# A change to a kernel

A Trainium2 kernel in raw Bass. Each change is traced through the code before it is run; then its result is given, and at the end why.

## The inputs

From the reference program:

~~~python
kernel_name = 'mk_flamingo_gated_d1_seqx_r8_158b79'
~~~

The reference program's inputs, by name, type and shape:

~~~text
x: float32 [4, 256, 256]
ctx_512: float32 [4, 256, 64]
g_xattn: float32 [1]
g_ffn: float32 [1]
L0_xattn_W_k: float32 [64, 64]
L0_xattn_b_k: float32 [64]
L0_xattn_ln_gamma: float32 [256]
L0_xattn_ln_beta: float32 [256]
L0_ffn_gate_weight: float32 [16, 256]
L0_ffn_e_score_correction_bias: float32 [16]
L0_ffn_gate_w: float32 [16, 128, 256]
L0_ffn_up_w: float32 [16, 128, 256]
L0_ffn_down_w: float32 [16, 256, 128]
L0_ffn_sh_gate_w: float32 [256, 256]
L0_ffn_sh_up_w: float32 [256, 256]
L0_ffn_sh_down_w: float32 [256, 256]
~~~

## The kernel

This version passes the check below.

~~~python
from contextlib import ExitStack
import concourse.bass as bass
from concourse import mybir
F32 = mybir.dt.float32
F32R = mybir.dt.float32r
ALU = mybir.AluOpType
ACT = mybir.ActivationFunctionType
AX = mybir.AxisListType
P = 128
B, S, D = 4, 256, 256
CD = 64
E, FE = 16, 128
FS = 256
GROUPS, TOPK_GROUPS, TOPK = 4, 2, 4
ROUTED_SCALE = 2.5
NT = B * S // P
HALF = 4
HTOK = HALF * P
C = D // P
NSH = FS // P
NF = NSH + E
WCOL = 2 * C * P + D
GU = 2 * C * P
SIM_SCALE = float(D) ** -0.5
LN_EPS, SIM_EPS = 1e-5, 1e-6
PEN = float(2.0 ** 127)
OUT_OF_GROUP = -PEN / 2
WEIGHTED_LAST = (NSH, NSH + 1)
V_GAMMA, V_BETA, V_BIAS, V_GATES = 0, S, 2 * S, 2 * S + E
VROW = 2 * S + E + 2
def build(nc, x, ctxw, vecs, route_w, w_packed, out):
    x_v = x.rearrange("(t p) d -> p t d", p=P)
    out_v = out.rearrange("(t p) d -> p t d", p=P)
    w_v = w_packed.rearrange("n p c -> p n c")
    weight_rows = nc.dram_tensor("weight_rows", (2 * E, HTOK), F32, kind="Internal").ap()
    with ExitStack() as ctx:
        def sb(name, shape, dt=F32):
            return ctx.enter_context(nc.sbuf_tensor(name, shape, dt))
        def sem(name):
            return ctx.enter_context(nc.semaphore(name))
        bank = [ctx.enter_context(nc.psum_tensor(f"bank{i}", [P, 512], F32)) for i in range(8)]
        gate_ps, up_ps = bank[0:2], bank[2:4]
        acc_ps = [bank[4:6], bank[6:8]]
        kv_ps, kvT_ps = bank[4], [bank[5], bank[6], bank[5], bank[5]]
        lnT_ps = [bank[0], bank[1], bank[6], bank[7]]
        qT_ps = [bank[2], bank[3], bank[6], bank[7]]
        sim_ps = [bank[0], bank[1], bank[6], bank[7]]
        hT_ps = [bank[2], bank[3], bank[6], bank[7]]
        logitT_ps, logit_ps = [bank[4], bank[6]], [bank[5], bank[7]]
        first_row_ps = bank[6]
        fin_ps = [bank[4], bank[5], bank[0], bank[1]]
        ident = sb("ident", [P, P])
        before = sb("before", [P, GROUPS, GROUPS])
        zeros = sb("zeros", [P, HTOK], F32R)
        half_neg = sb("half_neg", [P, 2])
        vec = sb("vec", [P, VROW])
        gamma, beta = vec[:, V_GAMMA:V_GAMMA + S], vec[:, V_BETA:V_BETA + S]
        gamma_scaled = sb("gamma_scaled", [P, S])
        gates = sb("gates", [P, 2])
        cw = sb("cw", [CD + 1, B * S + CD])
        gw = sb("gw", [P, C, E])
        gw_parts = sb("gw_parts", [P, C, 2 * E], F32R)
        kv = sb("kv", [P, NT, CD])
        kvT = sb("kvT", [CD, B * S])
        xs = sb("xs", [P, NT, D])
        ln = sb("ln", [P, NT, D])
        lnT = sb("lnT", [P, B, C, S])
        qT = sb("qT", [CD, B, S])
        centred = sb("centred", [P, NT, S])
        logit = sb("logit", [P, NT, S])
        prob = sb("prob", [P, NT, S])
        x1 = sb("x1", [P, NT, D])
        hid = ln
        hT_hi = sb("hT_hi", [P, 2, C, HTOK], F32R)
        hT_lo = sb("hT_lo", [P, 2, C, HTOK], F32R)
        stats = sb("stats", [P, 3, NT, 6])
        meanvar = sb("meanvar", [P, 3, NT, 2])
        var_eps = sb("var_eps", [P, 3, NT])
        rstd = sb("rstd", [P, 3, NT])
        shift = sb("shift", [P, HALF])
        neg_max = sb("neg_max", [P, NT])
        exp_sum = sb("exp_sum", [P, NT])
        exp_rec = sb("exp_rec", [P, NT])
        attn_scale = sb("attn_scale", [P, NT])
        logitT = sb("logitT", [2 * E, 2, HTOK])
        route_logit = sb("route_logit", [P, 2, HALF, E])
        inv_score = sb("inv_score", [P, 2, HALF, E])
        score = sb("score", [P, NT, E])
        choice = sb("choice", [P, HALF, E])
        pairs = sb("pairs", [P, HALF * GROUPS, 6])
        gscore = sb("gscore", [P, HALF, GROUPS])
        beats = sb("beats", [P, HALF, GROUPS * GROUPS])
        ties = sb("ties", [P, HALF, GROUPS * GROUPS])
        rank = sb("rank", [P, HALF * GROUPS])
        masked = sb("masked", [P, HALF, E])
        top8 = sb("top8", [P, HALF, 8])
        replaced = sb("replaced", [P, HALF, E])
        picked = sb("picked", [P, HALF, E])
        pick_w = sb("pick_w", [P, HALF, E])
        w_sum = sb("w_sum", [P, HALF])
        w_rec = sb("w_rec", [P, HALF])
        w_tok = sb("w_tok", [P, 2, E, HALF])
        w_blk = sb("w_blk", [P, 2, E * HALF])
        w_raw = sb("w_raw", [P, NF, WCOL])
        w_hi, w_lo = sb("w_hi", [P, 2, WCOL], F32R), sb("w_lo", [P, 2, WCOL], F32R)
        w_row = sb("w_row", [P, 2, HTOK])
        silu_g = sb("silu_g", [P, 2, HTOK])
        weighted = sb("weighted", [P, 2, HTOK])
        act_f = sb("act_f", [P, 2, HTOK])
        act_hi, act_lo = sb("act_hi", [P, 2, HTOK], F32R), sb("act_lo", [P, 2, HTOK], F32R)
        ffnT = sb("ffnT", [P, 2, C, HTOK])
        x_in = [sem(f"x_in{b}") for b in range(B)]
        ctxw_in, vec_in, gw_in = sem("ctxw_in"), sem("vec_in"), sem("gw_in")
        w_in = [sem(f"w_in{i}") for i in range(2)]
        row_in = [sem(f"row_in{i}") for i in range(2)]
        rows_out = [sem(f"rows_out{c}") for c in range(2)]
        out_done = sem("out_done")
        ident_ready, consts_ready = sem("ident_ready"), sem("consts_ready")
        gates_ready, zeros_ready, warm_done = sem("gates_ready"), sem("zeros_ready"), sem("warm_done")
        kv_done, kvT_done = sem("kv_done"), sem("kvT_done")
        kv_ready, kvT_ready = sem("kv_ready"), sem("kvT_ready")
        dve_order = sem("dve_order")
        var_ready, rstd_ready = sem("var_ready"), sem("rstd_ready")
        def per_batch(name):
            return [sem(f"{name}{b}") for b in range(B)]
        ln_ready, lnT_done, lnT_ready = per_batch("ln_ready"), per_batch("lnT_done"), per_batch("lnT_ready")
        qT_done, qT_ready = per_batch("qT_done"), per_batch("qT_ready")
        sim_done, sim_read = per_batch("sim_done"), per_batch("sim_read")
        logits_ready, scale_ready, x1_ready = per_batch("logits_ready"), per_batch("scale_ready"), per_batch("x1_ready")
        max_ready, exp_ready = per_batch("max_ready"), per_batch("exp_ready")
        hid_ready, hT_done = per_batch("hid_ready"), per_batch("hT_done")
        hThi_ready, hTlo_ready = per_batch("hThi_ready"), per_batch("hTlo_ready")
        scaled_ready, gamma_ready, shift_ready = sem("scaled_ready"), sem("gamma_ready"), sem("shift_ready")
        gwhi_ready, gwlo_ready = sem("gwhi_ready"), sem("gwlo_ready")
        logitT_done, logitT_ready = sem("logitT_done"), sem("logitT_ready")
        logit_done, route_logit_ready, score_ready = sem("logit_done"), sem("route_logit_ready"), sem("score_ready")
        weights_ready, blk_ready, first_row_done = sem("weights_ready"), sem("blk_ready"), sem("first_row_done")
        hi_gu, hi_d = sem("hi_gu"), sem("hi_d")
        lo_gu, lo_d = sem("lo_gu"), sem("lo_d")
        gate_done, up_done, down_done = sem("gate_done"), sem("up_done"), sem("down_done")
        silu_done, weighted_done = sem("silu_done"), sem("weighted_done")
        act_done, acthi_done, actlo_done = sem("act_done"), sem("acthi_done"), sem("actlo_done")
        ffn0_ready, ffn1_ready = sem("ffn0_ready"), sem("ffn1_ready")
        fin_done, res_ready = sem("fin_done"), sem("res_ready")
        block = ctx.enter_context(nc.Block())
        def tiles(b):
            return (2 * b, 2 * b + 1)
        def batch_cols(b):
            return slice(b % 2 * S, (b % 2 + 1) * S)
        def spans(first):
            return (slice(0, S), slice(S, HTOK)) if first == 2 * NF - 1 else (slice(0, HTOK),)
        def summed(b):
            return NF if b < 2 else 2 * NF + 1
        def each_step(eng, step, between):
            def straight(first, last):
                for k in range(first, last):
                    step(k, k % 2, k)
                    for piece in between.get(k, ()):
                        piece()
            def loop(first, last):
                with eng.Fori(first // 2, last // 2) as j:
                    for s in range(2):
                        step(2 * j + s, s, first)
            straight(0, NF + 2)
            loop(NF + 2, 2 * NF - 2)
            straight(2 * NF - 2, 2 * NF)
        @block.sync
        def _(sp):
            def load_slice(n, par):
                sp.dma_start(w_raw[:, bass.ds(n, 1), :], w_v[:, bass.ds(n, 1), :]).then_inc(w_in[par], 16)
            def load_row(row, par):
                sp.dma_start(w_row[:, par, :], weight_rows[bass.ds(row, 1), :].partition_broadcast(P)
                             .rearrange("p o t -> p (o t)")).then_inc(row_in[par], 16)
            def write_rows(h):
                sp.wait_ge(blk_ready, h + 1)
                rows = weight_rows[h * E:(h + 1) * E, :].rearrange("(c n) (t q k) -> c q (n t) k", c=2, q=4, k=32)
                for c in range(2):
                    sp.dma_start(rows[c], w_blk[:, h, 32 * c:32 * c + 32]).then_inc(rows_out[c], 16)
            for b in range(B):
                sp.dma_start(xs[:, 2 * b:2 * b + 2, :], x_v[:, 2 * b:2 * b + 2, :]).then_inc(x_in[b], 16)
            ahead = 8
            for n in range(ahead):
                if n >= 2:
                    sp.wait_ge(w_in[n % 2], 16 * (n // 2))
                load_slice(n, n % 2)
            write_rows(0)
            sp.wait_ge(rows_out[0], 16)
            load_row(1, 1)
            sp.wait_ge(rows_out[1], 16)
            with sp.Fori(ahead // 2, NF // 2) as j:
                for s in range(2):
                    sp.wait_ge(w_in[s], 16 * j)
                    load_slice(2 * j + s, s)
                    sp.wait_ge(act_done, 2 * j + (s + 1 - ahead + NSH))
                    load_row(2 * j + (s + 2 - ahead), s)
            with sp.Fori(NF // 2, NF // 2 + (E - 2 - (NF - ahead)) // 2) as j:
                for s in range(2):
                    sp.wait_ge(act_done, 2 * j + (s + 1 - ahead + NSH))
                    load_row(2 * j + (s + 2 - ahead), s)
            write_rows(1)
            for c in range(2):
                sp.wait_ge(rows_out[c], 32)
            with sp.Fori(E // 2, E) as j:
                for s in range(2):
                    sp.wait_ge(act_done, 2 * j + (s - 1 + 2 * NSH))
                    load_row(2 * j + s, s)
            for b in range(B):
                sp.wait_ge(res_ready, b + 1)
                sp.dma_start(out_v[:, 2 * b:2 * b + 2, :], x1[:, 2 * b:2 * b + 2, :]).then_inc(out_done, 16)
            sp.wait_ge(out_done, 16 * B)
        @block.gpsimd
        def _(pool):
            nc.gpsimd.memset(half_neg[:], -0.5).then_inc(consts_ready, 1)
            nc.gpsimd.memset(ident[:], 0.0).then_inc(ident_ready, 1)
            pool.wait_ge(ident_ready, 1)
            nc.gpsimd.affine_select(out=ident[:], in_=ident[:], compare_op=ALU.not_equal, fill=1.0,
                                    base=0, pattern=[[-1, P]], channel_multiplier=1).then_inc(ident_ready, 1)
            nc.gpsimd.memset(before[:], 0.0).then_inc(consts_ready, 1)
            pool.wait_ge(consts_ready, 2)
            for g in range(GROUPS):
                nc.gpsimd.memset(before[:, g, g:g + 1], 0.5 - TOPK_GROUPS).then_inc(consts_ready, 1)
                if g >= 1:
                    nc.gpsimd.memset(before[:, g, 0:g], 1.0).then_inc(consts_ready, 1)
            roots = [0]
            def root(layer, b):
                roots[0] += 1
                pool.wait_ge(var_ready, roots[0])
                t = slice(2 * b, 2 * b + 2)
                nc.gpsimd.tensor_tensor(rstd[:, layer, t], var_eps[:, layer, t], half_neg[:], ALU.pow)\
                  .then_inc(rstd_ready, 1)
            def low(k, n, par, cols, high, done):
                pool.wait_ge(high, k + 1)
                nc.gpsimd.tensor_tensor(w_lo[:, par, cols], w_raw[:, bass.ds(n, 1), cols].rearrange("p o c -> p (o c)"),
                                        w_hi[:, par, cols].bitcast(F32), ALU.subtract).then_inc(done, 1)
            def low_gu(k, n, par):
                low(k, n, par, slice(0, GU), hi_gu, lo_gu)
            def low_d(k, n, par):
                low(k, n, par, slice(GU, WCOL), hi_d, lo_d)
            def step(k, par, first):
                base = 0 if first + 2 < NF else NF
                if first + 2 < 2 * NF:
                    low_gu(k + 2, k + (2 - base), par)
                base = 0 if first + 1 < NF else NF
                if first + 1 < 2 * NF:
                    low_d(k + 1, k + (1 - base), 1 - par)
            for b in range(B):
                root(0, b)
            pool.wait_ge(gwhi_ready, 1)
            nc.gpsimd.tensor_tensor(gw_parts[:, :, E:2 * E], gw[:], gw_parts[:, :, 0:E].bitcast(F32), ALU.subtract)\
              .then_inc(gwlo_ready, 1)
            low_gu(0, 0, 0)
            root(1, 0)
            root(1, 1)
            pool.wait_ge(scaled_ready, 1)
            nc.gpsimd.tensor_tensor(x1[:, 3, :], prob[:, 3, :], xs[:, 3, :], ALU.add).then_inc(x1_ready[1], 1)
            root(2, 0)
            root(2, 1)
            pool.wait_ge(hid_ready[1], 2)
            low_d(0, 0, 0)
            low_gu(1, 1, 1)
            root(1, 2)
            each_step(pool, step, {2: [lambda: root(1, 3)], 8: [lambda: root(2, 2)], 10: [lambda: root(2, 3)]})
        @block.scalar
        def _(act):
            act.dma_start(cw[:], ctxw).then_inc(ctxw_in, 16)
            act.dma_start(vec[:], vecs.partition_broadcast(P).rearrange("p o v -> p (o v)")).then_inc(vec_in, 16)
            act.dma_start(gw[:], route_w.rearrange("(c p) e -> p c e", p=P)).then_inc(gw_in, 16)
            def high(n, par, cols, done):
                nc.scalar.copy(w_hi[:, par, cols], w_raw[:, bass.ds(n, 1), cols].rearrange("p o c -> p (o c)"))\
                  .then_inc(done, 1)
            def high_gu(k, n, par, landed, free=True):
                if landed is not None:
                    act.wait_ge(w_in[par], landed)
                if free:
                    act.wait_ge(up_done, k - 1)
                high(n, par, slice(0, GU), hi_gu)
            def high_d(k, n, par, free=True):
                if free:
                    act.wait_ge(down_done, k - 1)
                high(n, par, slice(GU, WCOL), hi_d)
            def kvT_copy(b):
                act.wait_ge(kvT_done, b + 1)
                nc.scalar.copy(kvT[:, b * S:(b + 1) * S], kvT_ps[b][0:CD, batch_cols(b)]).then_inc(kvT_ready, 1)
            def kv_copy(h):
                act.wait_ge(kv_done, h + 1)
                nc.scalar.copy(kv[:, HALF * h:HALF * h + HALF, :].rearrange("p t d -> p (t d)"),
                               kv_ps[:, 0:HALF * CD]).then_inc(kv_ready, 1)
            def ln_copy(b):
                act.wait_ge(lnT_done[b], 1)
                nc.scalar.copy(lnT[:, b, :, :].rearrange("p c t -> p (c t)"), lnT_ps[b][:, :])\
                  .then_inc(lnT_ready[b], 1)
            def q_copy(b):
                act.wait_ge(qT_done[b], 1)
                nc.scalar.copy(qT[:, b, :], qT_ps[b][0:CD, 0:S]).then_inc(qT_ready[b], 1)
            def softmax_exp(b):
                act.wait_ge(max_ready[b], 1)
                for t in tiles(b):
                    nc.scalar.activation(prob[:, t, :], logit[:, t, :], ACT.Exp, bias=neg_max[:, t:t + 1],
                                         accum_out=exp_sum[:, t:t + 1]).then_inc(exp_ready[b], 1)
            def hidden_high(b):
                act.wait_ge(hT_done[b], 1)
                nc.scalar.copy(hT_hi[:, b // 2, :, b % 2 * S:(b % 2 + 1) * S],
                               hT_ps[b][:, :].rearrange("p (c t) -> p c t", c=C)).then_inc(hThi_ready[b], 1)
            def logitT_copy(h):
                act.wait_ge(logitT_done, h + 1)
                nc.scalar.copy(logitT[:, h, :], logitT_ps[h][0:2 * E, :]).then_inc(logitT_ready, 1)
            def logit_exp(h):
                act.wait_ge(route_logit_ready, h + 1)
                nc.scalar.activation(inv_score[:, h, :, :], route_logit[:, h, :, :], ACT.Exp, scale=-1.0)\
                  .then_inc(score_ready, 1)
            def step(k, par, first):
                act.wait_ge(gate_done, k + 1)
                if first >= 2:
                    act.wait_ge(act_done, k - 1)
                nc.scalar.activation(silu_g[:, par, :], gate_ps[par][:, :], ACT.Silu).then_inc(silu_done, 1)
                if first in table_change:
                    table_change[first]()
                base = 0 if first + 2 < NF else NF
                if first + 2 < 2 * NF:
                    high_gu(k + 2, k + (2 - base), par, None if base else 8 * (k + (2 - par)) + 16)
                base = 0 if first + 1 < NF else NF
                if first + 1 < 2 * NF:
                    high_d(k + 1, k + (1 - base), 1 - par, first >= 1)
            def ffn_copy(b):
                act.wait_ge(down_done, summed(b))
                nc.scalar.copy(ffnT[:, b // 2, 0, batch_cols(b)], acc_ps[b // 2][0][:, batch_cols(b)])\
                  .then_inc(ffn0_ready, 1)
            table_change = {6: lambda: (softmax_exp(2), softmax_exp(3)), 15: lambda: logit_exp(1)}
            kv_copy(0)
            kvT_copy(0)
            kvT_copy(1)
            act.wait_ge(vec_in, 16)
            nc.scalar.activation(gates[:], vec[:, V_GATES:V_GATES + 2], ACT.Tanh).then_inc(gates_ready, 1)
            nc.scalar.activation(gamma_scaled[:], gamma, ACT.Copy, scale=SIM_SCALE).then_inc(gamma_ready, 1)
            act.wait_ge(gw_in, 16)
            nc.scalar.copy(gw_parts[:, :, 0:E], gw[:]).then_inc(gwhi_ready, 1)
            ln_copy(0)
            ln_copy(1)
            q_copy(0)
            high_gu(0, 0, 0, 16, False)
            kv_copy(1)
            q_copy(1)
            kvT_copy(2)
            act.wait_ge(shift_ready, 1)
            for t in range(HALF, NT):
                nc.scalar.activation(ln[:, t, :], xs[:, t, :], ACT.Identity, scale=rstd[:, 0, t:t + 1],
                                     bias=shift[:, t - HALF:t - HALF + 1]).then_inc(ln_ready[t // 2], 1)
            softmax_exp(0)
            kvT_copy(3)
            ln_copy(2)
            ln_copy(3)
            softmax_exp(1)
            q_copy(2)
            q_copy(3)
            act.wait_ge(scale_ready[1], 1)
            nc.scalar.activation(prob[:, 3, :], prob[:, 3, :], ACT.Copy, scale=attn_scale[:, 3:4])\
              .then_inc(scaled_ready, 1)
            high_d(0, 0, 0, False)
            high_gu(1, 1, 1, 16, False)
            hidden_high(0)
            hidden_high(1)
            logitT_copy(0)
            logit_exp(0)
            each_step(act, step, {
                12: [lambda: hidden_high(2), lambda: hidden_high(3)],
                13: [lambda: logitT_copy(1)],
                NF: [lambda: ffn_copy(0), lambda: ffn_copy(1)],
            })
            ffn_copy(2)
            ffn_copy(3)
        @block.vector
        def _(dve):
            order = [0]
            def mark(ins):
                order[0] += 1
                ins.then_inc(dve_order, 1)
                return order[0]
            def link(ins):
                dve.wait_ge(dve_order, mark(ins))
            def mean_var(layer, b, source, scale2, eps):
                marks = [mark(nc.vector.bn_stats(stats[:, layer, t, :], source(t))) for t in tiles(b)]
                for t, stats_done in zip(tiles(b), marks):
                    dve.wait_ge(dve_order, stats_done)
                    ins = nc.vector.bn_aggr(meanvar[:, layer, t, :], stats[:, layer, t, :])
                link(ins)
                ts = slice(2 * b, 2 * b + 2)
                nc.vector.tensor_scalar(var_eps[:, layer, ts], meanvar[:, layer, ts, 1], scale2, eps,
                                        ALU.mult, ALU.add).then_inc(var_ready, 1)
            def normalise(layer, b, n_root, source, dst, ready):
                dve.wait_ge(rstd_ready, n_root)
                for t in tiles(b):
                    nc.vector.tensor_scalar(dst[:, t, :], source[:, t, :], meanvar[:, layer, t, 0:1],
                                            rstd[:, layer, t:t + 1], ALU.subtract, ALU.mult).then_inc(ready[b], 1)
            def x_stats(b):
                dve.wait_ge(x_in[b], 16)
                mean_var(0, b, lambda t: xs[:, t, :], 1.0, LN_EPS)
            def sim_of(b, t):
                return sim_ps[b][:, (t % 2) * S:(t % 2 + 1) * S]
            def sim_stats(b):
                dve.wait_ge(sim_done[b], 1)
                mean_var(1, b, lambda t: sim_of(b, t), SIM_SCALE ** 2, SIM_EPS)
            def sim_centre(b):
                for t in tiles(b):
                    nc.vector.scalar_tensor_tensor(centred[:, t, :], sim_of(b, t), meanvar[:, 1, t, 0:1], gamma_scaled[:],
                                                   ALU.subtract, ALU.mult).then_inc(sim_read[b], 1)
            def sim_logits(b, n_root):
                dve.wait_ge(rstd_ready, n_root)
                dve.wait_ge(sim_read[b], 2)
                for t in tiles(b):
                    ins = nc.vector.scalar_tensor_tensor(logit[:, t, :], centred[:, t, :], rstd[:, 1, t:t + 1], beta,
                                                         ALU.mult, ALU.add)
                link(ins)
                ts = slice(2 * b, 2 * b + 2)
                nc.vector.tensor_reduce(neg_max[:, ts], logit[:, ts, :], AX.X, ALU.max, negate=True)\
                  .then_inc(max_ready[b], 1)
            def attention_scale(b):
                ts = slice(2 * b, 2 * b + 2)
                dve.wait_ge(exp_ready[b], 2)
                link(nc.vector.reciprocal(exp_rec[:, ts], exp_sum[:, ts]))
                nc.vector.tensor_scalar(attn_scale[:, ts], exp_rec[:, ts], gates[:, 0:1], None, ALU.mult)\
                  .then_inc(scale_ready[b], 1)
            def residual(b, ts=None):
                dve.wait_ge(scale_ready[b], 1)
                for t in ts or tiles(b):
                    nc.vector.scalar_tensor_tensor(x1[:, t, :], prob[:, t, :], attn_scale[:, t:t + 1], xs[:, t, :],
                                                   ALU.mult, ALU.add).then_inc(x1_ready[b], 1)
            def x1_stats(b):
                dve.wait_ge(x1_ready[b], 2)
                mean_var(2, b, lambda t: x1[:, t, :], 1.0, LN_EPS)
            def hidden_low(b):
                dve.wait_ge(hThi_ready[b], 1)
                cols = slice(b % 2 * S, (b % 2 + 1) * S)
                nc.vector.tensor_tensor(hT_lo[:, b // 2, :, cols], hT_ps[b][:, :].rearrange("p (c t) -> p c t", c=C),
                                        hT_hi[:, b // 2, :, cols].bitcast(F32), ALU.subtract)\
                  .then_inc(hTlo_ready[b], 1)
            def step(k, par, first):
                dve.wait_ge(silu_done, k + 1)
                gated = silu_g
                late = first in WEIGHTED_LAST
                if not late and not (first < NSH or NF <= first < NF + NSH):
                    routed = k + (1 - NSH if first < NF else 1 - 2 * NSH)
                    dve.wait_ge(row_in[par], 8 * (routed - (1 - par)))
                    nc.vector.tensor_tensor(weighted[:, par, :], silu_g[:, par, :], w_row[:, par, :], ALU.mult)\
                      .then_inc(weighted_done, 1)
                    dve.wait_ge(weighted_done, routed - len(WEIGHTED_LAST))
                    gated = weighted
                dve.wait_ge(up_done, k + 1)
                if first >= 2:
                    dve.wait_ge(actlo_done, k - 1)
                if first >= 2:
                    dve.wait_ge(down_done, k - 1)
                if not late:
                    for toks in spans(first):
                        nc.vector.tensor_tensor(act_hi[:, par, toks], up_ps[par][:, toks], gated[:, par, toks],
                                                ALU.mult).then_inc(acthi_done, 1)
                for toks in spans(first):
                    ins = nc.vector.tensor_tensor(act_f[:, par, toks], up_ps[par][:, toks], gated[:, par, toks],
                                                  ALU.mult)
                    if not late:
                        ins.then_inc(act_done, 1)
                if late:
                    link(ins)
                    if first == NSH:
                        dve.wait_ge(first_row_done, 1)
                        row = first_row_ps[:, :]
                    else:
                        dve.wait_ge(row_in[par], 16)
                        row = w_row[:, par, :]
                    ins = nc.vector.tensor_tensor(act_f[:, par, :], act_f[:, par, :], row, ALU.mult)
                    ins.then_inc(act_done, 1)
                    dve.wait_ge(act_done, k + 1)
                    nc.vector.tensor_copy(act_hi[:, par, :], act_f[:, par, :]).then_inc(acthi_done, 1)
                for s, toks in enumerate(spans(first)):
                    dve.wait_ge(acthi_done, k + (s + 1))
                    dve.wait_ge(act_done, k + (s + 1))
                    nc.vector.tensor_tensor(act_lo[:, par, toks], act_f[:, par, toks],
                                            act_hi[:, par, toks].bitcast(F32), ALU.subtract).then_inc(actlo_done, 1)
            member = choice[:].rearrange("p t (g m) -> p (t g) m", g=GROUPS)
            def add_logits(h):
                dve.wait_ge(logit_done, h + 1)
                both = logit_ps[h][:, 0:HALF * 2 * E].rearrange("p (t r e) -> p t e r", r=2, e=E)
                nc.vector.tensor_reduce(route_logit[:, h, :, :], both, AX.X, ALU.add).then_inc(route_logit_ready, 1)
            def score_groups(h):
                dve.wait_ge(score_ready, h + 1)
                bias = vec[:, V_BIAS:V_BIAS + E].unsqueeze(1).to_broadcast([P, HALF, E])
                link(nc.vector.tensor_scalar(inv_score[:, h], inv_score[:, h], 1.0, None, ALU.add))
                link(nc.vector.reciprocal(score[:, HALF * h:HALF * h + HALF, :], inv_score[:, h]))
                link(nc.vector.tensor_tensor(choice[:], score[:, HALF * h:HALF * h + HALF, :], bias, ALU.add))
                nc.vector.tensor_tensor(pairs[:, :, 0:3], member[:, :, 0:3], member[:, :, 1:4], ALU.add)
                nc.vector.tensor_tensor(pairs[:, :, 3:5], member[:, :, 0:2], member[:, :, 2:4], ALU.add)
                link(nc.vector.tensor_tensor(pairs[:, :, 5:6], member[:, :, 0:1], member[:, :, 3:4], ALU.add))
                link(nc.vector.tensor_reduce(gscore[:].rearrange("p t g -> p (t g)"), pairs[:], AX.X, ALU.max))
            def rank_groups():
                def grid(a):
                    return a.rearrange("p t (g h) -> p t g h", g=GROUPS)
                other = gscore[:].unsqueeze(2).to_broadcast([P, HALF, GROUPS, GROUPS])
                own = gscore[:].unsqueeze(3).to_broadcast([P, HALF, GROUPS, GROUPS])
                nc.vector.tensor_tensor(grid(beats[:]), other, own, ALU.is_gt)
                link(nc.vector.tensor_tensor(grid(ties[:]), other, own, ALU.is_equal))
                earlier = before[:].rearrange("p g h -> p (g h)").unsqueeze(1).to_broadcast([P, HALF, GROUPS * GROUPS])
                link(nc.vector.tensor_tensor(ties[:], ties[:], earlier, ALU.mult))
                link(nc.vector.tensor_tensor(beats[:], beats[:], ties[:], ALU.add))
                link(nc.vector.tensor_reduce(rank[:], beats[:].rearrange("p t (g h) -> p (t g) h", g=GROUPS),
                                             AX.X, ALU.add))
            def mask_groups():
                link(nc.vector.scalar_tensor_tensor(masked[:].rearrange("p t (g m) -> p (t g) m", g=GROUPS),
                                                    rank[:].unsqueeze(2).to_broadcast([P, HALF * GROUPS, E // GROUPS]),
                                                    -PEN, member, ALU.mult, ALU.min))
                for t in range(HALF):
                    ins = nc.vector.max(top8[:, t, :], masked[:, t, :])
                link(ins)
                link(nc.vector.memset(top8[:, :, TOPK:8], OUT_OF_GROUP))
                for t in range(HALF):
                    ins = nc.vector.match_replace(replaced[:, t, :], top8[:, t, :], masked[:, t, :], OUT_OF_GROUP)
                link(ins)
            def pick_experts(h):
                link(nc.vector.tensor_tensor(picked[:], masked[:], replaced[:], ALU.not_equal))
                link(nc.vector.tensor_tensor(pick_w[:], picked[:], score[:, HALF * h:HALF * h + HALF, :], ALU.mult))
                link(nc.vector.tensor_reduce(w_sum[:], pick_w[:], AX.X, ALU.add))
                link(nc.vector.tensor_scalar(w_sum[:], w_sum[:], 1.0 / ROUTED_SCALE, 1e-20 / ROUTED_SCALE,
                                             ALU.mult, ALU.add))
                link(nc.vector.reciprocal(w_rec[:], w_sum[:]))
                ins = nc.vector.tensor_tensor(w_tok[:, h, :, :].rearrange("p e t -> p t e"), pick_w[:],
                                              w_rec[:].unsqueeze(2).to_broadcast([P, HALF, E]), ALU.mult)
                ins.then_inc(weights_ready, 1)
                dve.wait_ge(weights_ready, h + 1)
                nc.vector.transpose(w_blk[:, h, :], w_tok[:, h, :, :].rearrange("p e t -> p (e t)"))\
                  .then_inc(blk_ready, 1)
            def ffn_copy(b):
                dve.wait_ge(down_done, summed(b))
                nc.vector.tensor_copy(ffnT[:, b // 2, 1, batch_cols(b)], acc_ps[b // 2][1][:, batch_cols(b)])\
                  .then_inc(ffn1_ready, 1)
            def result(b):
                dve.wait_ge(fin_done, b + 1)
                own = x1[:, 2 * b:2 * b + 2, :].rearrange("p t d -> p (t d)")
                nc.vector.scalar_tensor_tensor(own, fin_ps[b][:, :], gates[:, 1:2], own, ALU.mult, ALU.add)\
                  .then_inc(res_ready, 1)
            nc.vector.memset(zeros[:].bitcast(F32), 0.0).then_inc(zeros_ready, 1)
            x_stats(0)
            x_stats(1)
            normalise(0, 0, 1, xs, ln, ln_ready)
            normalise(0, 1, 2, xs, ln, ln_ready)
            x_stats(2)
            x_stats(3)
            dve.wait_ge(gamma_ready, 1)
            sim_stats(0)
            dve.wait_ge(rstd_ready, 4)
            nc.vector.scalar_tensor_tensor(shift[:], meanvar[:, 0, HALF:NT, 0], -1.0, rstd[:, 0, HALF:NT],
                                           ALU.mult, ALU.mult).then_inc(shift_ready, 1)
            sim_centre(0)
            sim_logits(0, 5)
            sim_stats(1)
            sim_centre(1)
            sim_logits(1, 6)
            dve.wait_ge(gates_ready, 1)
            attention_scale(0)
            residual(0)
            attention_scale(1)
            x1_stats(0)
            residual(1, (2,))
            x1_stats(1)
            normalise(2, 0, 7, x1, hid, hid_ready)
            normalise(2, 1, 8, x1, hid, hid_ready)
            hidden_low(0)
            hidden_low(1)
            sim_stats(2)
            sim_centre(2)
            dve.wait_ge(consts_ready, 2 + 2 * GROUPS - 1)
            add_logits(0)
            score_groups(0)
            each_step(dve, step, {
                0: [rank_groups, mask_groups],
                1: [lambda: pick_experts(0)],
                2: [lambda: sim_stats(3), lambda: sim_centre(3)],
                4: [lambda: sim_logits(2, 9)],
                5: [lambda: sim_logits(3, 10)],
                7: [lambda: attention_scale(2), lambda: residual(2)],
                8: [lambda: x1_stats(2)],
                9: [lambda: attention_scale(3), lambda: residual(3)],
                10: [lambda: x1_stats(3)],
                11: [lambda: normalise(2, 2, 11, x1, hid, hid_ready), lambda: normalise(2, 3, 12, x1, hid, hid_ready)],
                12: [lambda: hidden_low(2), lambda: hidden_low(3)],
                14: [lambda: add_logits(1)],
                15: [lambda: score_groups(1), rank_groups],
                16: [mask_groups],
                17: [lambda: pick_experts(1)],
                NF: [lambda: ffn_copy(0), lambda: ffn_copy(1)],
                NF + 1: [lambda: result(0), lambda: result(1)],
            })
            ffn_copy(2)
            ffn_copy(3)
            result(2)
            result(3)
        @block.tensor
        def _(pe):
            wk = cw[:, B * S:B * S + CD]
            def project(h):
                for t in range(HALF):
                    positions = slice((HALF * h + t) * P, (HALF * h + t + 1) * P)
                    last = nc.tensor.matmul(kv_ps[:, t * CD:(t + 1) * CD], cw[:, positions], wk,
                                            start=True, stop=True)
                last.then_inc(kv_done, 1)
            def project_transposed(b):
                nc.tensor.matmul(kvT_ps[b][0:CD, batch_cols(b)], wk, cw[:, b * S:(b + 1) * S], start=True, stop=True)\
                  .then_inc(kvT_done, 1)
            def transposes(b, dst, source, ready, done):
                for i, t in enumerate(tiles(b)):
                    pe.wait_ge(ready[b], i + 1)
                    for c in range(C):
                        last = nc.tensor.transpose(dst[b][:, c * S + i * P:c * S + (i + 1) * P],
                                                   source[:, t, c * P:(c + 1) * P], ident[:])
                last.then_inc(done[b], 1)
            def query(b):
                pe.wait_ge(lnT_ready[b], 1)
                pe.wait_ge(kv_ready, b // 2 + 1)
                for c in range(C):
                    last = nc.tensor.matmul(qT_ps[b][0:CD, 0:S], kv[:, 2 * b + c, :], lnT[:, b, c, :],
                                            start=(c == 0), stop=(c == C - 1))
                last.then_inc(qT_done[b], 1)
            def similarity(b):
                pe.wait_ge(qT_ready[b], 1)
                pe.wait_ge(kvT_ready, b + 1)
                for i in range(2):
                    last = nc.tensor.matmul(sim_ps[b][:, i * S:(i + 1) * S], qT[:, b, i * P:(i + 1) * P],
                                            kvT[:, b * S:(b + 1) * S], start=True, stop=True)
                last.then_inc(sim_done[b], 1)
            def hidden(b):
                pe.wait_ge(sim_read[b], 2)
                transposes(b, hT_ps, hid, hid_ready, hT_done)
            def route(h):
                for b in (2 * h, 2 * h + 1):
                    pe.wait_ge(hThi_ready[b], 1)
                pe.wait_ge(gwlo_ready, 1)
                pe.wait_ge(kv_ready, 2)
                pe.wait_ge(kvT_ready, B)
                if h == 1:
                    pe.wait_ge(hTlo_ready[2], 1)
                    pe.wait_ge(hTlo_ready[3], 1)
                moving = [(c, m) for m in (hT_hi, hT_lo) for c in range(C)]
                for i, (c, m) in enumerate(moving):
                    if i == C:
                        for b in (2 * h, 2 * h + 1):
                            pe.wait_ge(hTlo_ready[b], 1)
                    last = nc.tensor.matmul(logitT_ps[h][0:2 * E, :], gw_parts[:, c, :], m[:, h, c, :],
                                            start=(i == 0), stop=(i == len(moving) - 1))
                last.then_inc(logitT_done, 1)
            def route_back(h):
                pe.wait_ge(logitT_ready, h + 1)
                for t in range(HALF):
                    last = nc.tensor.transpose(logit_ps[h][:, t * 2 * E:(t + 1) * 2 * E],
                                               logitT[:, h, t * P:(t + 1) * P], ident[0:2 * E, 0:2 * E])
                last.then_inc(logit_done, 1)
            def first_row():
                pe.wait_ge(weights_ready, 1)
                pe.wait_ge(sim_read[2], 2)
                for t in range(HALF):
                    last = nc.tensor.transpose(first_row_ps[:, t * P:(t + 1) * P],
                                               w_tok[:, 0, 0, t:t + 1].to_broadcast([P, P]), ident[:])
                last.then_inc(first_row_done, 1)
            def product(k, dst, w0, moving, par, midway=None):
                parts = [(w_hi, c, m) for c in range(C) for m in moving[c]]
                parts += [(w_lo, c, moving[c][0]) for c in range(C)]
                for i, (w, c, m) in enumerate(parts):
                    if midway is not None and i == len(parts) // 2:
                        midway()
                    if w is w_lo:
                        pe.wait_ge(lo_gu, k + 1)
                    last = nc.tensor.matmul(dst, w[:, par, w0 + c * P:w0 + (c + 1) * P], m, start=i == 0,
                                            stop=i == len(parts) - 1, skip_group_check=True)
                return last
            def first_gate(b):
                pe.wait_ge(hi_gu, 1)
                pe.wait_ge(lo_gu, 1)
                pe.wait_ge(hThi_ready[b], 1)
                for i, (w, m) in enumerate(((w_hi, hT_hi), (w_lo, hT_hi), (w_hi, hT_lo))):
                    if m is hT_lo:
                        pe.wait_ge(hTlo_ready[b], 1)
                    for c in range(C):
                        last = nc.tensor.matmul(gate_ps[0][:, batch_cols(b)], w[:, 0, c * P:(c + 1) * P],
                                                m[:, 0, c, batch_cols(b)], start=i == c == 0,
                                                stop=i == 2 and c == C - 1, skip_group_check=True)
                return last
            def gate_up(k, par, half, first):
                pe.wait_ge(hi_gu, k + 1)
                moving = [(hT_hi[:, half, c, :], hT_lo[:, half, c, :]) for c in range(C)]
                if first >= 2:
                    pe.wait_ge(silu_done, k - 1)
                if first == 0:
                    first_gate(1).then_inc(gate_done, 1)
                    route_back(0)
                else:
                    midway = first_row if first == NSH + 1 else None
                    product(k, gate_ps[par][:, :], 0, moving, par, midway).then_inc(gate_done, 1)
                if first >= 2:
                    pe.wait_ge(act_done, k - 1)
                product(k, up_ps[par][:, :], C * P, moving, par).then_inc(up_done, 1)
            def down(k, par, half, start, token_spans=spans(0)):
                pe.wait_ge(hi_d, k + 1)
                pe.wait_ge(lo_d, k + 1)
                for s, toks in enumerate(token_spans):
                    pe.wait_ge(acthi_done, k + (s + 1))
                    for i, (w, m) in enumerate(((w_hi, act_hi), (w_lo, act_hi), (w_hi, act_lo))):
                        if m is act_lo:
                            pe.wait_ge(actlo_done, k + (s + 1))
                        for c in range(C):
                            cols = slice(GU + c * P, GU + (c + 1) * P)
                            last = nc.tensor.matmul(acc_ps[half][c][:, toks], w[:, par, cols], m[:, par, toks],
                                                    start=start and i == 0, stop=i == 2, skip_group_check=True)
                    last.then_inc(down_done, 1)
            def step(k, par, first):
                gate_up(k, par, int(first >= NF), first)
                if first == 1:
                    pe.wait_ge(score_ready, 1)
                if first == NF + 1:
                    pe.wait_ge(score_ready, 2)
                if first >= 1:
                    down(k - 1, 1 - par, int(first - 1 >= NF), first - 1 in (0, NF))
            def finish(b):
                copied = 2 if b < 2 else b + 1
                pe.wait_ge(ffn0_ready, copied)
                pe.wait_ge(ffn1_ready, copied)
                if b >= 2:
                    pe.wait_ge(silu_done, 2 * NF - 3 + b)
                for i in range(2):
                    for c in range(C):
                        tok = slice((b % 2 * 2 + i) * P, (b % 2 * 2 + i + 1) * P)
                        last = nc.tensor.transpose(fin_ps[b][:, i * D + c * P:i * D + (c + 1) * P],
                                                   ffnT[:, b // 2, c, tok], ident[:])
                last.then_inc(fin_done, 1)
            def keep_warm(n, spare):
                for i in range(n):
                    last = nc.tensor.matmul(spare[:, :], zeros[:, 0:P], zeros[:], start=True, stop=True)
                last.then_inc(warm_done, 1)
            pe.wait_ge(zeros_ready, 1)
            keep_warm(10, bank[7])
            pe.wait_ge(ctxw_in, 16)
            project(0)
            project_transposed(0)
            project_transposed(1)
            keep_warm(3, bank[7])
            pe.wait_ge(ident_ready, 2)
            transposes(0, lnT_ps, ln, ln_ready, lnT_done)
            transposes(1, lnT_ps, ln, ln_ready, lnT_done)
            keep_warm(2, bank[7])
            query(0)
            pe.wait_ge(kv_ready, 1)
            project(1)
            similarity(0)
            query(1)
            pe.wait_ge(kvT_ready, 2)
            project_transposed(2)
            similarity(1)
            keep_warm(4, bank[7])
            pe.wait_ge(kvT_ready, 3)
            project_transposed(3)
            for b in (2, 3):
                transposes(b, lnT_ps, ln, ln_ready, lnT_done)
            for b in (2, 3):
                query(b)
            for b in (2, 3):
                similarity(b)
            keep_warm(6, bank[5])
            hidden(0)
            hidden(1)
            first_gate(0)
            route(0)
            each_step(pe, step, {
                12: [lambda: hidden(2), lambda: hidden(3)],
                13: [lambda: route(1)],
                14: [lambda: route_back(1)],
                NF + 1: [lambda: finish(0), lambda: finish(1)],
            })
            down(2 * NF - 1, 1, 1, False, spans(2 * NF - 1))
            finish(2)
            finish(3)
def kernel(x, ctx_512, g_xattn, g_ffn, L0_xattn_W_k, L0_xattn_b_k, L0_xattn_ln_gamma, L0_xattn_ln_beta,
           L0_ffn_gate_weight, L0_ffn_e_score_correction_bias, L0_ffn_gate_w, L0_ffn_up_w, L0_ffn_down_w,
           L0_ffn_sh_gate_w, L0_ffn_sh_up_w, L0_ffn_sh_down_w):
    import numpy as np
    import concourse.bacc as bacc
    from concourse.bass_utils import run_bass_kernel_spmd as run
    def arr(a):
        return np.asarray(a)
    def slices(gate, up, down):
        n = gate.shape[0]
        parts = [w.transpose(0, 2, 1).reshape(n, C, P, P).transpose(0, 2, 1, 3).reshape(n, P, C * P)
                 for w in (gate, up)]
        return np.concatenate(parts + [down.transpose(0, 2, 1)], axis=2)
    tokens = B * S
    ctxT = arr(ctx_512).reshape(tokens, CD).T
    ones = np.ones((1, tokens), np.float32)
    wk = np.concatenate([arr(L0_xattn_W_k).T, arr(L0_xattn_b_k).reshape(1, CD)], axis=0)
    sh = slices(arr(L0_ffn_sh_gate_w).reshape(NSH, P, D), arr(L0_ffn_sh_up_w).reshape(NSH, P, D),
                arr(L0_ffn_sh_down_w).reshape(D, NSH, P).transpose(1, 0, 2))
    arrays = {
        "x_in": arr(x).reshape(tokens, D),
        "ctxw_in": np.concatenate([np.concatenate([ctxT, ones], axis=0), wk], axis=1),
        "vecs_in": np.concatenate([arr(a).reshape(-1) for a in (
            L0_xattn_ln_gamma, L0_xattn_ln_beta, L0_ffn_e_score_correction_bias, g_xattn, g_ffn)]).reshape(1, -1),
        "route_in": arr(L0_ffn_gate_weight).T,
        "w_in": np.concatenate([sh, slices(arr(L0_ffn_gate_w), arr(L0_ffn_up_w), arr(L0_ffn_down_w))], axis=0),
    }
    arrays = {k: np.ascontiguousarray(v) for k, v in arrays.items()}
    nc = bacc.Bacc("TRN2", target_bir_lowering=False, num_devices=1)
    args = [nc.dram_tensor(k, v.shape, F32, kind="ExternalInput").ap() for k, v in arrays.items()]
    out = nc.dram_tensor("out", (tokens, D), F32, kind="ExternalOutput").ap()
    build(nc, *args, out)
    r = run(nc, [arrays], core_ids=[0])
    return r.results[0]["out"].reshape(B, S, D)
~~~

## The check

Each version is built for the chip and then run in the instruction-level simulator with its race detector on. The run must end, and the outputs must be finite and agree with the reference within bounds. A version can fail by a data race, a semaphore race, a deadlock, NaN or inf, wrong values, a read of memory that it has not written, or a refusal by the build. The simulator fills memory that was never written with NaN and refuses most reads of bytes that still belong to an earlier tile. The race detector takes semaphore waits and drains, with what follows from them, as order. Queue order serves between TensorE's matmuls and transposes, except in the row-tile case below; on another engine it does not order a compute instruction's write after an earlier compute instruction's read, whatever the distance. It also counts as data races, when nothing orders them, two engines on one PSUM bank and 32-partition quadrant, reads included; two matmuls from different row tiles of one tiling mode into one bank and quadrant; and two Pool instructions in which different Q7 cores both read or both write the same 16 partitions, the cores being counted from each operand's start partition. A wait on an engine's compute instruction covers its earlier compute instructions. Most reads of SBUF or PSUM bytes last written under another tensor's name are refused, padding included.

## Change 1, to the kernel above

~~~diff
--- before.py
+++ after.py
@@ -104,9 +104,7 @@
         w_raw = sb("w_raw", [P, NF, WCOL])
         w_hi, w_lo = sb("w_hi", [P, 2, WCOL], F32R), sb("w_lo", [P, 2, WCOL], F32R)
         w_row = sb("w_row", [P, 2, HTOK])
-        silu_g = sb("silu_g", [P, 2, HTOK])
         weighted = sb("weighted", [P, 2, HTOK])
-        act_f = sb("act_f", [P, 2, HTOK])
         act_hi, act_lo = sb("act_hi", [P, 2, HTOK], F32R), sb("act_lo", [P, 2, HTOK], F32R)
         ffnT = sb("ffnT", [P, 2, C, HTOK])
         x_in = [sem(f"x_in{b}") for b in range(B)]
@@ -310,9 +308,7 @@
                   .then_inc(score_ready, 1)
             def step(k, par, first):
                 act.wait_ge(gate_done, k + 1)
-                if first >= 2:
-                    act.wait_ge(act_done, k - 1)
-                nc.scalar.activation(silu_g[:, par, :], gate_ps[par][:, :], ACT.Silu).then_inc(silu_done, 1)
+                nc.scalar.activation(gate_ps[par][:, :], gate_ps[par][:, :], ACT.Silu).then_inc(silu_done, 1)
                 if first in table_change:
                     table_change[first]()
                 base = 0 if first + 2 < NF else NF
@@ -435,26 +431,24 @@
                   .then_inc(hTlo_ready[b], 1)
             def step(k, par, first):
                 dve.wait_ge(silu_done, k + 1)
-                gated = silu_g
+                gated = gate_ps[par][:, :]
                 late = first in WEIGHTED_LAST
                 if not late and not (first < NSH or NF <= first < NF + NSH):
                     routed = k + (1 - NSH if first < NF else 1 - 2 * NSH)
                     dve.wait_ge(row_in[par], 8 * (routed - (1 - par)))
-                    nc.vector.tensor_tensor(weighted[:, par, :], silu_g[:, par, :], w_row[:, par, :], ALU.mult)\
+                    nc.vector.tensor_tensor(weighted[:, par, :], gated, w_row[:, par, :], ALU.mult)\
                       .then_inc(weighted_done, 1)
                     dve.wait_ge(weighted_done, routed - len(WEIGHTED_LAST))
-                    gated = weighted
+                    gated = weighted[:, par, :]
                 dve.wait_ge(up_done, k + 1)
-                if first >= 2:
-                    dve.wait_ge(actlo_done, k - 1)
                 if first >= 2:
                     dve.wait_ge(down_done, k - 1)
                 if not late:
                     for toks in spans(first):
-                        nc.vector.tensor_tensor(act_hi[:, par, toks], up_ps[par][:, toks], gated[:, par, toks],
+                        nc.vector.tensor_tensor(act_hi[:, par, toks], up_ps[par][:, toks], gated[:, toks],
                                                 ALU.mult).then_inc(acthi_done, 1)
                 for toks in spans(first):
-                    ins = nc.vector.tensor_tensor(act_f[:, par, toks], up_ps[par][:, toks], gated[:, par, toks],
+                    ins = nc.vector.tensor_tensor(up_ps[par][:, toks], up_ps[par][:, toks], gated[:, toks],
                                                   ALU.mult)
                     if not late:
                         ins.then_inc(act_done, 1)
@@ -466,14 +460,14 @@
                     else:
                         dve.wait_ge(row_in[par], 16)
                         row = w_row[:, par, :]
-                    ins = nc.vector.tensor_tensor(act_f[:, par, :], act_f[:, par, :], row, ALU.mult)
+                    ins = nc.vector.tensor_tensor(up_ps[par][:, :], up_ps[par][:, :], row, ALU.mult)
                     ins.then_inc(act_done, 1)
                     dve.wait_ge(act_done, k + 1)
-                    nc.vector.tensor_copy(act_hi[:, par, :], act_f[:, par, :]).then_inc(acthi_done, 1)
+                    nc.vector.tensor_copy(act_hi[:, par, :], up_ps[par][:, :]).then_inc(acthi_done, 1)
                 for s, toks in enumerate(spans(first)):
                     dve.wait_ge(acthi_done, k + (s + 1))
                     dve.wait_ge(act_done, k + (s + 1))
-                    nc.vector.tensor_tensor(act_lo[:, par, toks], act_f[:, par, toks],
+                    nc.vector.tensor_tensor(act_lo[:, par, toks], up_ps[par][:, toks],
                                             act_hi[:, par, toks].bitcast(F32), ALU.subtract).then_inc(actlo_done, 1)
             member = choice[:].rearrange("p t (g m) -> p (t g) m", g=GROUPS)
             def add_logits(h):
@@ -684,7 +678,7 @@
                 pe.wait_ge(hi_gu, k + 1)
                 moving = [(hT_hi[:, half, c, :], hT_lo[:, half, c, :]) for c in range(C)]
                 if first >= 2:
-                    pe.wait_ge(silu_done, k - 1)
+                    pe.wait_ge(act_done, k - 1)
                 if first == 0:
                     first_gate(1).then_inc(gate_done, 1)
                     route_back(0)
@@ -692,7 +686,7 @@
                     midway = first_row if first == NSH + 1 else None
                     product(k, gate_ps[par][:, :], 0, moving, par, midway).then_inc(gate_done, 1)
                 if first >= 2:
-                    pe.wait_ge(act_done, k - 1)
+                    pe.wait_ge(actlo_done, k - 1)
                 product(k, up_ps[par][:, :], C * P, moving, par).then_inc(up_done, 1)
             def down(k, par, half, start, token_spans=spans(0)):
                 pe.wait_ge(hi_d, k + 1)
@@ -720,7 +714,7 @@
                 pe.wait_ge(ffn0_ready, copied)
                 pe.wait_ge(ffn1_ready, copied)
                 if b >= 2:
-                    pe.wait_ge(silu_done, 2 * NF - 3 + b)
+                    pe.wait_ge(act_done, 2 * NF - 3 + b + b % 2)
                 for i in range(2):
                     for c in range(C):
                         tok = slice((b % 2 * 2 + i) * P, (b % 2 * 2 + i + 1) * P)
~~~

### Trace

1. Hunks in order.
   - Allocation: `silu_g` and `act_f` go; each held 2 x 512 fp32 per partition.
   - ACT `step`: Silu now writes `gate_ps[par]` (bank 0 or 1) in place, and the wait `act_done >= k - 1` is gone.
   - DVE `step`, first part: `gated` is `gate_ps[par][:, :]` or `weighted[:, par, :]`, and the wait `actlo_done >= k - 1` is gone. The fp32 product goes to `up_ps[par]` (bank 2 or 3) instead of `act_f`.
   - DVE `step`, late part: the row multiply, the copy to `act_hi` and the subtraction use `up_ps[par]`.
   - PE `gate_up`: the gate guard becomes `act_done >= k - 1`, and the up guard becomes `actlo_done >= k - 1`.
   - PE `finish`: the guard for b >= 2 becomes `act_done >= 2 * NF - 3 + b + b % 2`.

2. Are the removed names still used? `silu_g` had one writer (Silu) and DVE readers, all rewritten. `act_f` likewise. `gated[:, toks]` has two dimensions in both cases, which matches `gate_ps[par][:, :]` and `weighted[:, par, :]`. SBUF use only shrinks.

3. Can PE overwrite a gate bank that is still needed? NF = 2 + 16 = 18. At k=2, par=0, PE waits for `act_done >= 1`. Step 0 raises `act_done` on the product that reads `gate_ps[0]`, after the `act_hi` product has read it. At k=9, `act_done >= 8` covers step 7. In a routed step the `weighted` product comes before the increment, and a wait on an engine's compute instruction covers its earlier compute instructions. At k=35 the wait is 34, which means steps 0 to 33. In late steps the increment sits on the row multiply, after the gate read. The gate bank is guarded against PE.

4. Is the up bank guarded? At k=2, `actlo_done >= 1` means step 0's subtraction, the last reader of `up_ps[0]`, has finished. At k=20 it is 19, which is step 18. The last step alone has two spans, so no earlier count shifts. PE is held correctly.

5. What replaces ACT's `act_done` wait? Silu for k waits for `gate_done >= k + 1`. PE raises that after its own wait `act_done >= k - 1`, so ACT follows the DVE reads of step k-2. At k=0 and 1, the sim and lnT uses of banks 0 and 1 precede `hidden`. DVE read `sim_ps[0]` and `sim_ps[1]` before `sim_read`, and PE waits on that before writing the gates. Silu writes elementwise over its own input, and fp32 into PSUM is legal for ScalarE.

6. What replaces DVE's `actlo_done` wait? DVE waits for `up_done >= k + 1`, and PE raised that only after `actlo_done >= k - 1`. Reuse of `act_hi[par]` is thus after the old subtraction's read. PE's own reads of both halves remain covered by `down_done >= k - 1`. That removal holds.

7. Do two engines meet on one bank? Banks 0 and 1 pass PE, ACT, DVE, PE through `gate_done`, `silu_done` and `act_done`. Banks 2 and 3 pass PE, DVE, PE through `up_done` and `actlo_done`. ACT works on the other gate bank when it runs ahead: Silu for k+1 uses 1-par.

8. `finish` uses `fin_ps[2]` = bank 0 and `fin_ps[3]` = bank 1. For b=2 the wait is 36-3+2 = 35, so step 34, the last user of bank 0, is done. For b=3 it is 36-3+3+1 = 37. Steps 0 to 34 give 35 increments and step 35 gives two, hence 37. Bank 1 has been read by then, so the count is enough.

9. Now the DVE instructions inside a plain step, k=0, par=0, `toks` = 0:512:
   `tensor_tensor(act_hi[:, par, toks], up_ps[par][:, toks], gated[:, toks], ...)`, incrementing `acthi_done`, then
   `tensor_tensor(up_ps[par][:, toks], up_ps[par][:, toks], gated[:, toks], ...)`, incrementing `act_done`.
   The first reads all 512 columns of bank 2, and the second writes them. Is there a wait between? The loops are adjacent, and the first `dve.wait_ge(acthi_done, k + (s + 1))` stands after the second product. Before the change the second wrote `act_f`, which the first did not touch. The check gives no order on this engine to a write after an earlier read. Here the read is in `act_hi`'s product and the write has no semaphore or drain in front of it.

10. Does any other wait fall between them? None: `up_done` and `down_done` are both before the first product, so neither covers it. A middle trip, k=10, has `gated = weighted[:, 0, :]` and the same pair on `up_ps[0]`. At k=35, spans 0:256 and 256:512 are read in one loop and written in the next, still with no wait. The pair is unordered in all non-late steps.

11. Late steps, k=2 and 3 of the first half: the first product is skipped, `link(ins)` orders the in-place product before the row multiply, and `act_done >= k + 1` precedes the copy. Only reads follow, until PE's guarded write. No such pair arises there.

12. Are the operands legal? In shared steps (k=0, 1, 18, 19) both inputs are in PSUM: `up_ps[par]` and `gate_ps[par]`. Late steps do the same, and at k=2 the row multiply takes `up_ps[0]` and `first_row_ps`, bank 6. The Trainium skill's PSUM page allows a VectorE instruction one tensor input from PSUM. A second reads as zeros, and no error is reported. That would zero the shared experts and give wrong values on the chip. Whether the builder refuses it is not shown in the printed lines.

13. Weighing: the cross-engine waits all close. Two faults remain. The unordered read and write of `up_ps[0]` is present on every schedule from step 0, under the check's stated rule. The double PSUM input breaks an operand rule; it would come first only if the build tests it. The forecast is a data race on the up bank between the `act_hi` product and the in-place product, with a build refusal as the next likeliest outcome.

Verdict before the run: it fails with a data race (chance of passing: 5 in 100).

### Result

The version was refused by the build.

~~~text
AssertionError: tensor_tensor: in0 and in1 cannot both be in PSUM; an instruction reads at most one non-scalar input from PSUM (copy one to SBUF first)
  line 565, in _: each_step(dve, step, {
  line 162, in each_step: straight(0, NF + 2)
  line 155, in straight: step(k, k % 2, k)
  line 448, in step: nc.vector.tensor_tensor(act_hi[:, par, toks], up_ps[par][:, toks], gated[:, toks],
~~~

## Trying a fix

Step 12 found it: line 448's inputs are `up_ps[par]` and in-place-Silu `gate_ps[par]`, both PSUM; the k=2 row multiply repeats it with `first_row_ps`. One SBUF operand is needed; `weighted` supplies it without a new buffer. Step 9's unordered product pair needs an `acthi_done` wait.

~~~diff
--- before.py
+++ after.py
@@ -309,5 +309,5 @@
             def step(k, par, first):
                 act.wait_ge(gate_done, k + 1)
-                nc.scalar.activation(gate_ps[par][:, :], gate_ps[par][:, :], ACT.Silu).then_inc(silu_done, 1)
+                nc.scalar.activation(weighted[:, par, :], gate_ps[par][:, :], ACT.Silu).then_inc(silu_done, 1)
                 if first in table_change:
                     table_change[first]()
@@ -432,5 +432,5 @@
             def step(k, par, first):
                 dve.wait_ge(silu_done, k + 1)
-                gated = gate_ps[par][:, :]
+                gated = weighted[:, par, :]
                 late = first in WEIGHTED_LAST
                 if not late and not (first < NSH or NF <= first < NF + NSH):
@@ -448,6 +448,9 @@
                         nc.vector.tensor_tensor(act_hi[:, par, toks], up_ps[par][:, toks], gated[:, toks],
                                                 ALU.mult).then_inc(acthi_done, 1)
-                for toks in spans(first):
-                    ins = nc.vector.tensor_tensor(up_ps[par][:, toks], up_ps[par][:, toks], gated[:, toks],
+                for s, toks in enumerate(spans(first)):
+                    if not late:
+                        dve.wait_ge(acthi_done, k + (s + 1))
+                    ins = nc.vector.tensor_tensor(gated[:, toks] if late else up_ps[par][:, toks],
+                                                  up_ps[par][:, toks], gated[:, toks],
                                                   ALU.mult)
                     if not late:
@@ -461,5 +464,5 @@
                         dve.wait_ge(row_in[par], 16)
                         row = w_row[:, par, :]
-                    ins = nc.vector.tensor_tensor(up_ps[par][:, :], up_ps[par][:, :], row, ALU.mult)
+                    ins = nc.vector.tensor_tensor(up_ps[par][:, :], gated, row, ALU.mult)
                     ins.then_inc(act_done, 1)
                     dve.wait_ge(act_done, k + 1)
~~~

Every VectorE product then has at most one PSUM input, and both dropped buffers stay gone. Silu of step k reuses `weighted[par]` after `gate_done`, which PE raises past `act_done >= k - 1`, so step k-2's reads are over. The new waits count k+1, and 36 and 37 at k=35, matching the increments. The late product overwrites its own SBUF input, and `link` orders the row multiply. The remaining risk is an unseen build rule or an overlooked same-engine hazard; it looks small. Chance of passing: 88 in 100.

The patched version passed the check.

The run confirms that the refusal is gone and that the check finds no other fault; the patched version was not run on a chip. It cures the fault. It gives up Silu's in-place write to the gate bank and, in non-late steps, any overlap of the two up-bank products. The `acthi_done` wait between them follows the stated rule, but its need is not proven.

## Why change 1 failed

A VectorE `tensor_tensor` may take at most one non-scalar input from PSUM. The builder enforces this limit, and the Trainium skill's PSUM page states it too. The original kernel kept to it through its SBUF tensors: `silu_g` was the other input of every product with an up bank in shared and late steps, and `act_f` was the other input of the late row multiply beside `first_row_ps`.

On a chip. The build refuses this version, so no program exists and nothing reaches a chip.

The trace in hindsight. Step 13 went wrong. Step 12 had found the illegal operands and their rule, but left the refusal open, and step 13 ranked a race first. The check builds each version before it runs it, so an illegal operand at k=0 was the likeliest first failure. Step 2 compared only shapes of `gated`, where the memory space was the deciding property.

Steps 9 and 10 called the read of the up bank in the `act_hi` product and the following in-place write unordered, and step 13 took a detector failure from it as the likeliest outcome. No run bears that out. The failing version never reached the detector, and the patched version has a wait between the two, so its pass does not show what the detector makes of the pair without one.

To carry over. When a change moves an intermediate from SBUF into PSUM, list the memory of both tensor inputs of each VectorE instruction that reads it, in every branch. Rank a broken operand rule that the build may test ahead of a race, since the build comes before the run.
